# A change to a kernel

A Trainium2 kernel in Tile for eight cores. Each change is traced through the code before it is run; then its result is given, and at the end why.

## The reference

~~~python
import numpy as np
import jax
import jax.numpy as jnp
def _softmax(x, axis=-1):
    return jax.nn.softmax(x, axis=axis)
def _gelu(x):
    return jax.nn.gelu(x, approximate=True)
def _silu(x):
    return jax.nn.silu(x)
def _sigmoid(x):
    return jax.nn.sigmoid(x)
def _layernorm(x, axis=-1, eps=1e-05):
    m = jnp.mean(x, axis=axis, keepdims=True)
    v = jnp.var(x, axis=axis, keepdims=True)
    return (x - m) / jnp.sqrt(v + eps)
def _scatter_add(tgt, idx, src, axis=0):
    return tgt.at[idx].add(src)
def _segment_sum(src, seg, n):
    return jax.ops.segment_sum(src, seg, n)
kernel_name = 'mk_adj_resnorm_d1_adj_r2_cd0312'
def setup_float32(seed: int=0):
    np.random.seed(seed)
    _w = jnp.asarray
    def _rec_inputs():
        import jax
        import jax.numpy as jnp
        _gk = jax.random.key(0)
        x = -0.000929 + 1 * jax.random.normal(jax.random.fold_in(_gk, 1), (2048, 256), jnp.float32)
        _a = jax.random.bernoulli(jax.random.fold_in(_gk, 2), 0.00390625, (2048, 2048))
        _af = _a.astype(jnp.float32)
        _af = _af * jax.random.uniform(jax.random.fold_in(_gk, 3), (2048, 2048), jnp.float32, 0.05, 5.22011)
        adj = _af
        return (x, adj)
    x, adj = _rec_inputs()
    def _L0_gnn_setup():
        import jax, jax.numpy as jnp
        import numpy as np
        N = 1024
        HID = 256
        H = 8
        key = jax.random.key(0)
        ks = jax.random.split(key, 8)
        x = jax.random.normal(ks[0], (N, HID), dtype=jnp.float32)
        sp = jax.random.normal(ks[1], (N, N), dtype=jnp.float32)
        zero_mask = jax.random.uniform(ks[2], (N, N)) < 0.2
        spatial_encoding = jnp.where(zero_mask, 0.0, sp)
        edge_encoding = jax.random.normal(ks[3], (N, N), dtype=jnp.float32)
        s = 1.0 / np.sqrt(HID)
        Wq = jax.random.normal(ks[4], (HID, HID * H), dtype=jnp.float32) * s
        Wk = jax.random.normal(ks[5], (HID, HID * H), dtype=jnp.float32) * s
        Wv = jax.random.normal(ks[6], (HID, HID * H), dtype=jnp.float32) * s
        Wout = jax.random.normal(ks[7], (HID * H, HID), dtype=jnp.float32) * (1.0 / np.sqrt(HID * H))
        return {'x': x, 'spatial_encoding': spatial_encoding, 'edge_encoding': edge_encoding, 'Wq': Wq, 'Wk': Wk, 'Wv': Wv, 'Wout': Wout}
    _L0_gnn_all = _L0_gnn_setup()
    _L0_gnn_in = {k: v for k, v in _L0_gnn_all.items() if k in ('Wq', 'Wk', 'Wv', 'Wout')}
    del _L0_gnn_all
    return {'x': x, 'adj': adj, 'L0_gnn_Wq': _L0_gnn_in['Wq'], 'L0_gnn_Wk': _L0_gnn_in['Wk'], 'L0_gnn_Wv': _L0_gnn_in['Wv'], 'L0_gnn_Wout': _L0_gnn_in['Wout']}
def reference_float32(x, adj, L0_gnn_Wq, L0_gnn_Wk, L0_gnn_Wv, L0_gnn_Wout):
    import jax
    import jax.numpy as jnp
    def _L0_gnn_ref(x, spatial_encoding, edge_encoding, Wq, Wk, Wv, Wout):
        import jax, jax.numpy as jnp
        import numpy as np
        N = 1024
        HID = 256
        H = 8
        n, d = x.shape
        h = Wq.shape[1] // d
        scale = d ** (-0.5)
        q = (x @ Wq).reshape(h, n, d)
        k = (x @ Wk).reshape(h, n, d)
        v = (x @ Wv).reshape(h, n, d)
        a = jnp.einsum('hnd,hmd->hnm', q, k) * scale
        a = a + spatial_encoding + edge_encoding
        mask = spatial_encoding == 0.0
        a = jnp.where(mask, -1000000.0, a)
        a = jax.nn.softmax(a, axis=-1)
        a = jnp.where(mask, 0.0, a)
        out = jnp.einsum('hnm,hmd->hnd', a, v)
        out = out.transpose(1, 0, 2).reshape(n, h * d)
        return out @ Wout
    x = _layernorm(x + _L0_gnn_ref(x, adj, adj, L0_gnn_Wq, L0_gnn_Wk, L0_gnn_Wv, L0_gnn_Wout), axis=-1)
    return x
_drawn_inputs = setup_float32
def setup_float32(seed=0):
    import zlib
    import numpy as np
    out = dict(_drawn_inputs(seed))
    spreads = {}
    factors = {}
    for name, (base, spread) in spreads.items():
        noise = np.random.default_rng([zlib.crc32(name.encode()), seed]).standard_normal(out[name].shape)
        drawn = base * np.exp(spread * noise) if base else spread * noise
        out[name] = jnp.asarray(drawn.astype(out[name].dtype))
    for name, factor in factors.items():
        out[name] = (out[name] * factor).astype(out[name].dtype)
    return out
def setup_inputs():
    return {k: jnp.asarray(v).astype(jnp.bfloat16) for k, v in setup_float32(0).items()}
def reference(**inputs):
    out = reference_float32(**{k: v.astype(jnp.float32) for k, v in inputs.items()})
    return jax.tree.map(lambda v: v.astype(jnp.bfloat16), out)
~~~

## The kernel

This version passes the check below.

~~~python
from contextlib import ExitStack
import concourse.bass as bass
from concourse import mybir
from concourse.masks import make_identity
CORES = ("core_a", "core_b", "hbm")
BF = mybir.dt.bfloat16
F32 = mybir.dt.float32
ALU = mybir.AluOpType
ACTF = mybir.ActivationFunctionType
AX = mybir.AxisListType
PE = mybir.EngineType.PE
DVE = mybir.EngineType.DVE
ACT = mybir.EngineType.Activation
SP = mybir.EngineType.SP
POOL = mybir.EngineType.Pool
SAFE = 34.0
def input_shard_spec():
    return {
        "x": (CORES, None),
    }
def kernel(tc, ins, outs):
    nc = tc.nc
    x, adj = ins["x"], ins["adj"]
    wq, wk, wv, wout = (ins["L0_gnn_W" + n] for n in ("q", "k", "v", "out"))
    out = outs[0]
    BLOCKS = [(0, 0, 4), (1, 0, 4), (2, 0, 4), (3, 0, 3), (3, 3, 1)]
    NB = 4
    with ExitStack() as st:
        const = st.enter_context(tc.sbuf_pool(name="const", bufs=1))
        work = st.enter_context(tc.sbuf_pool(name="work", bufs=2))
        ps = st.enter_context(tc.psum_pool(name="ps", bufs=4))
        pacc = st.enter_context(tc.psum_pool(name="pacc", bufs=1))
        early_stack = ExitStack()
        early = early_stack.enter_context(tc.sbuf_pool(name="early", bufs=1))
        dram = st.enter_context(tc.tile_pool(name="dram", bufs=1, space=bass.MemoryType.DRAM))
        xd = dram.tile([2048, 256], BF, name="xd")
        st.enter_context(tc.manual_schedule(engines={PE, ACT, DVE, SP, POOL}))
        nc.scalar.preload_act_table_set("natural_log_exp_and_others")
        ident = const.tile([128, 128], BF, name="ident")
        make_identity(nc, ident[:])
        xs = early.tile([128, 2, 256], BF, name="xs")
        nc.sync.dma_start(out=xs[:], in_=x.rearrange("(h p) k -> p h k", p=128))
        W = {n: early.tile([128, 2, 2048], BF, name="w" + n) for n in "kqv"}
        wdram = {"k": wk, "q": wq, "v": wv}
        def load_w(n, half, lo=0, hi=1024):
            cols = slice(half * 1024 + lo, half * 1024 + hi)
            nc.sync.dma_start(out=W[n][:, :, cols], in_=wdram[n].rearrange("(h p) c -> p h c", p=128)[:, :, cols])
        adjt = [pool.tile([128, 2048], BF, name=f"adj{t}") for t, pool in enumerate((early, const))]
        def load_adj(t):
            rows = adj[bass.ds(pid * 256 + t * 128, 128), :]
            if t == 0:
                nc.sync.dma_start(out=adjt[0][:], in_=rows)
            else:
                rows = rows.rearrange("(b s q) m -> s b q m", b=2, s=4)
                for s in range(4):
                    nc.sync.dma_start(out=adjt[1][32 * s : 32 * s + 32, :], in_=rows[s])
        load_w("k", 0, 0, 256)
        load_w("k", 0, 256, 1024)
        load_w("k", 1)
        load_w("q", 0)
        pid = nc.sync.partition_id()
        load_w("q", 1)
        load_adj(0)
        load_w("v", 0, 0, 512)
        load_w("v", 0, 512, 1024)
        load_w("v", 1)
        wo = early.tile([128, 2, 256], BF, name="wo")
        nc.sync.dma_start(out=wo[:], in_=wout[bass.ds(pid * 256, 256), :].rearrange("(h p) k -> p h k", p=128))
        load_adj(1)
        xl = const.tile([64, 3, 256], BF, name="xl")
        nc.sync.dma_start(out=xl[:], in_=x[0:192, :].rearrange("(b w) k -> w b k", w=64))
        x64 = const.tile([128, 256], BF, name="x64")
        xsend = const.tile([128, 4, 256], BF, name="xsend")
        zw = early.tile([128, 512], BF, name="zw")
        nc.gpsimd.memset(zw[:], 0.0)
        eps = const.tile([128, 1], F32, name="eps")
        nc.vector.memset(eps[:], 1e-5)
        warm = ps.tile([128, 512], F32, name="warm", tag="s")
        for _ in range(2):
            nc.tensor.matmul(warm[:], zw[:, 0:128], zw[:], start=True, stop=True)
        sel = const.tile([128, 3, 128], BF, name="sel")
        nc.gpsimd.memset(sel[:], 0.0)
        s16 = early.tile([128, 16], BF, name="s16")
        with nc.allow_low_precision(reason="exact 0/1"):
            nc.vector.tensor_reduce(
                out=s16[:], in_=ident[:].rearrange("k (R p) -> k p R", p=16), axis=AX.X, op=ALU.add
            )
        for s in range(3):
            nc.gpsimd.tensor_copy(sel[:, s, 16 * s : 16 * s + 16], s16[:])
        nc.gpsimd.memset(x64[:], 0.0)
        nc.sync.dma_start(out=x64[0:64], in_=x[192:256, :])
        nc.sync.dma_start(out=xsend[64:128], in_=x.rearrange("(t p) k -> p t k", p=64))
        xT = [const.tile([128, 256], BF, name=f"xT{kc}") for kc in range(2)]
        for kc in range(2):
            pt = ps.tile([128, 256], BF, name="pt", tag="s")
            for h in range(2):
                nc.tensor.transpose(pt[:, h * 128 : h * 128 + 128], xs[:, h, kc * 128 : kc * 128 + 128], ident[:])
            if kc == 1:
                nc.scalar.copy(xT[kc][:], pt[:])
            else:
                nc.vector.tensor_copy(xT[kc][:], pt[:])
        wsend = const.tile([128, 2, 16, 64], BF, name="wsend")
        wsend1 = const.tile([128, 4, 512], BF, name="wsend1")
        every = const.tile([128, 2, 8, 16, 64], BF, name="every")
        every1 = const.tile([128, 8, 4, 16, 2, 16], BF, name="every1")
        precv = const.tile([64, 3, 8, 256], BF, name="precv")
        precv3 = const.tile([128, 3, 256], BF, name="precv3")
        precv4 = const.tile([128, 256], BF, name="precv4")
        ylast = const.tile([16, 8, 256], BF, name="ylast")
        yx = const.tile([128, 32, 256], BF, name="yx")
        yall = yx[0:64].rearrange("p (b R) k -> p b R k", b=NB)
        xall = yx[64:128].rearrange("p (R t) k -> p R (t k)", R=8)
        QT = const.tile([128, 2, 16, 8, 16], BF, name="QT")
        KT = const.tile([128, 2, 8, 256], BF, name="KT")
        VT = early.tile([128, 2, 8, 256], BF, name="VT")
        V = const.tile([128, 16, 257], BF, name="V")
        nc.gpsimd.memset(V[:, :, 256:257], 1.0)
        wn, nms = {}, {}
        def gate_dve(t):
            tt = const.tile([128, 2048], BF, name="tt")
            nc.vector.tensor_scalar(tt[:], adjt[t][:], 0.0, -1.0e30, ALU.is_equal, ALU.mult)
            yield
            nc.vector.tensor_tensor(adjt[t][:], tt[:], adjt[t][:], ALU.add)
            yield
            m1 = tt
            nc.vector.tensor_tensor(m1[:, 0:1024], adjt[t][:, 0:1024], adjt[t][:, 1024:2048], ALU.max)
            nc.vector.tensor_tensor(m1[:, 0:512], m1[:, 0:512], m1[:, 512:1024], ALU.max)
            yield
            nc.vector.tensor_tensor(m1[:, 0:256], m1[:, 0:256], m1[:, 256:512], ALU.max)
            mx = work.tile([128, 1], F32, name="mx")
            nc.vector.tensor_reduce(out=mx[:], in_=m1[:, 0:256], axis=AX.X, op=ALU.max)
            nm = nms[t] = work.tile([128, 1], F32, name="nm")
            nc.vector.tensor_scalar(nm[:], mx[:], -5.0e5, -2.0, ALU.max, ALU.mult)
            yield
        def gate_exp(t, g, lo=0, hi=4):
            if (g, lo) == (0, 0):
                wn[t] = [work.tile([128, 4, 256], BF, name=f"wn{i}") for i in range(2)]
            nc.scalar.activation(
                out=wn[t][g][:, lo:hi], in_=adjt[t][:].rearrange("n (r j) -> n j r", j=8)[:, 4 * g + lo : 4 * g + hi, :],
                func=ACTF.Exp, bias=nms[t][:], scale=2.0,
            )
        def gate_transpose_pe():
            pt = ps.tile([128, 8, 128], BF, name="ptw", tag="s")
            for c in range(8):
                nc.tensor.transpose(pt[:, c, :], wn[0][0][:, c // 2, (c % 2) * 128 : (c % 2) * 128 + 128], ident[:])
            nc.scalar.copy(
                wsend[:, :, 0:8, :].rearrange("p b c w -> p c b w"), pt[:].rearrange("p c (b w) -> p c b w", b=2)
            )
        def transpose32(dst, src):
            nc.vector.transpose(
                dst.rearrange("p u c n -> p c u n"), src.rearrange("n j (h u m) -> n (j h) u m", h=2, u=4)
            )
        def gate_transpose_dve():
            w0 = early.tile([128, 4, 8, 32], BF, name="w0")
            for i in range(2):
                transpose32(w0[:, :, 4 * i : 4 * i + 4, :], wn[0][1][:, 2 * i : 2 * i + 2])
            for d in range(4):
                for n in range(4):
                    u = (n + d) % 4
                    nc.gpsimd.tensor_copy(
                        wsend[32 * u : 32 * u + 32, n // 2, 8:16, 32 * (n % 2) : 32 * (n % 2) + 32],
                        w0[32 * n : 32 * n + 32, u],
                    )
        banks = {"n": 0}
        def bank(shape):
            banks["n"] += 1
            if banks["n"] % 2:
                return ps.tile(shape, F32, name="pp", tag="s")
            return pacc.tile(shape, F32, name="pa", tag=f"acc{banks['n'] // 2 % 4}")
        def project(n, j, on_act):
            if n == "q":
                for dc in range(2):
                    pp = bank([128, 256])
                    for kc in range(2):
                        nc.tensor.matmul(
                            pp[:], W[n][:, kc, j * 256 + dc * 128 : j * 256 + dc * 128 + 128], xT[kc][:],
                            start=(kc == 0), stop=(kc == 1),
                        )
                    dst = QT[:, dc].rearrange("d B R (l j) -> d R B l j", j=8)[:, :, :, :, j]
                    src = pp[:].rearrange("d (R B l) -> d R B l", R=8, B=16)
                    if dc == 0 or on_act:
                        nc.scalar.copy(dst, src)
                    else:
                        nc.vector.tensor_copy(dst, src)
                return
            if (n, j) == ("k", 0):
                pps = [bank([128, 256]) for _ in range(2)]
                for kc in range(2):
                    for dc in range(2):
                        nc.tensor.matmul(
                            pps[dc][:], W[n][:, kc, dc * 128 : dc * 128 + 128], xT[kc][:],
                            start=(kc == 0), stop=(kc == 1),
                        )
                nc.scalar.copy(KT[:, 0, 0, :], pps[0][:])
                nc.vector.tensor_copy(KT[:, 1, 0, :], pps[1][:])
                return
            pp = bank([128, 2, 256])
            for dc in range(2):
                for kc in range(2):
                    nc.tensor.matmul(
                        pp[:, dc, :], W[n][:, kc, j * 256 + dc * 128 : j * 256 + dc * 128 + 128], xT[kc][:],
                        start=(kc == 0), stop=(kc == 1),
                    )
            dst = (KT if n == "k" else VT)[:, :, j, :]
            if on_act:
                nc.scalar.copy(dst, pp[:])
            else:
                nc.vector.tensor_copy(dst, pp[:])
        ssq = {"k": W["k"], "q": W["q"]}
        norms = {n: const.tile([128, 2048], BF, name="norm" + n) for n in "kq"}
        sums = const.tile([128, 64], F32, name="sums")
        tops = const.tile([32, 64], F32, name="tops")
        top = const.tile([32, 2], F32, name="top")
        tops_all = const.tile([32, 8, 2], F32, name="tops_all")
        nc.gpsimd.memset(tops[:], 0.0)
        def square(n, dc, eng):
            v = KT[:, dc].rearrange("d j r -> d (j r)") if n == "k" else QT[:, dc].rearrange("d B R q -> d (B R q)")
            eng.tensor_tensor(ssq[n][:, dc], v, v, ALU.mult)
        def add_squares(n, eng):
            eng.tensor_tensor(norms[n][:], ssq[n][:, 0], ssq[n][:, 1], ALU.add)
        def longest(i, n, pool):
            for c in range(4):
                tr = pool.tile([128, 512], BF, name="tr")
                nc.vector.transpose(tr[:], norms[n][:, 512 * c : 512 * c + 512])
                yield
                nc.vector.tensor_reduce(
                    out=sums[:, 16 * c : 16 * c + 16], in_=tr[:].rearrange("p (c i) -> p c i", i=32), axis=AX.X, op=ALU.add
                )
                yield
            for u in range(1, 4):
                nc.vector.tensor_tensor(sums[0:32], sums[0:32], sums[32 * u : 32 * u + 32], ALU.add)
            nc.vector.tensor_reduce(out=tops[:, 32 * i : 32 * i + 1], in_=sums[0:32], axis=AX.X, op=ALU.max)
            yield
        def project_v2(mp, on_act):
            pp = bank([128, 2, 256])
            for h in range(2):
                for dc in range(2):
                    nc.tensor.matmul(
                        pp[:, h, :], VT[:, dc, mp, h * 128 : h * 128 + 128], wo[:, dc, :],
                        start=(dc == 0), stop=(dc == 1),
                    )
            if on_act:
                nc.scalar.copy(V[:, 2 * mp : 2 * mp + 2, 0:256], pp[:])
            else:
                nc.vector.tensor_copy(V[:, 2 * mp : 2 * mp + 2, 0:256], pp[:])
        with tc.collective(
            replica_groups=[list(range(8))], shared_outs=[every[:], every1[:], precv[:], precv3[:], yx[:], precv4[:], ylast[:], tops_all[:]], sems=16
        ) as cc:
            sems = list(cc.sems)
            def send(out_ap, in_ap, acquire, **kw):
                sem = sems.pop(0)
                inc = cc.remote_dma_broadcast_einops(out_ap, in_ap, remote_sem=sem, **kw)
                cc.wait_inc(sem, inc, acquire=[acquire])
            def gather_w(*parts):
                sem, inc, acquire = sems.pop(0), 0, []
                for b, mcs in parts:
                    dst = every[:, b, :, mcs, :]
                    inc += cc.remote_dma_broadcast_einops(
                        dst.rearrange("p R c n -> p R (c n)"), wsend[:, b, mcs, :].rearrange("p c n -> p (c n)"),
                        remote_sem=sem, repeat="R p e -> S p R e",
                    )
                    acquire.append(dst)
                cc.wait_inc(sem, inc, acquire=acquire)
            def guard():
                yield from longest(0, "k", work)
                yield from longest(1, "q", work)
                tt = work.tile([32, 64], F32, name="topst")
                nc.vector.transpose(tt[:], tops[:])
                nc.vector.tensor_reduce(out=top[:], in_=tt[:].rearrange("p (i c) -> p i c", i=2), axis=AX.X, op=ALU.max)
                send(tops_all[:], top[:], tops_all[:], repeat="R p f -> S p R f")
                send(xall, xsend[64:128].rearrange("p t k -> p (t k)"), xall, repeat="R p f -> S p R f")
                yield
            def safe_flag():
                pr = work.tile([32, 8], F32, name="pr")
                nc.vector.tensor_tensor(pr[:], tops_all[:, :, 0], tops_all[:, :, 1], ALU.mult)
                worst = work.tile([32, 1], F32, name="worst")
                nc.vector.tensor_reduce(out=worst[:], in_=pr[:], axis=AX.X, op=ALU.max)
                ok = work.tile([32, 1], mybir.dt.int32, name="ok")
                nc.vector.tensor_scalar(ok[:], worst[:], SAFE * SAFE * 256.0, None, ALU.is_le)
                return ok
            def recompute():
                wbuf = every[:].rearrange("p b R c n -> p (b R c n)")
                wview = {}
                for i, (n, w) in enumerate((("q", wq), ("k", wk), ("v", wv))):
                    wview[n] = wbuf[:, 4096 * i : 4096 * i + 4096].rearrange("p (h c) -> p h c", h=2)
                    nc.scalar.dma_start(out=wview[n], in_=w.rearrange("(h p) c -> p h c", p=128))
                wo_all = wbuf[:, 12288:16384].rearrange("p (g e) -> p g e", g=16)
                nc.scalar.dma_start(out=wo_all, in_=wout.rearrange("(g p) e -> p g e", p=128))
                nc.scalar.dma_start(
                    out=xd.rearrange("(R t p) k -> p (R t) k", R=8, t=4), in_=yx[64:128]
                )
                vt = every1[:].rearrange("p R s c b q -> p (R s c b q)")[:, 0:4096].rearrange("p (c j r) -> p c j r", c=2, j=8)
                with tc.sbuf_pool(name="slow", bufs=1) as slow:
                    yacc = slow.tile([128, 16, 256], F32, name="yacc")
                    nc.vector.memset(yacc[:], 0.0)
                    with tc.For_i(0, 8, 1) as h:
                        xh = slow.tile([128, 2, 256], BF, name="xh")
                        nc.scalar.dma_start(
                            out=xh[:], in_=xd.rearrange("(R h p) k -> R p h k", R=8, h=2)[bass.ds(h, 1)]
                        )
                        xt = slow.tile([128, 2, 256], BF, name="xt")
                        for kc in range(2):
                            pt = ps.tile([128, 256], BF, name="xpt", tag="s")
                            for i in range(2):
                                nc.tensor.transpose(
                                    pt[:, 128 * i : 128 * i + 128], xh[:, i, 128 * kc : 128 * kc + 128], ident[:]
                                )
                            nc.vector.tensor_copy(xt[:, kc], pt[:])
                        with tc.For_i(0, 8, 1) as j:
                            for n in "qkv":
                                for dc in range(2):
                                    pp = ps.tile([128, 256], F32, name="spp", tag="s")
                                    for kc in range(2):
                                        nc.tensor.matmul(
                                            pp[:], wview[n][:, kc, bass.ds(j * 256 + dc * 128, 128)], xt[:, kc],
                                            start=(kc == 0), stop=(kc == 1),
                                        )
                                    if n == "q":
                                        nc.vector.tensor_copy(
                                            QT[:, dc].rearrange("d B R (l j) -> d R B l j", j=8)[:, :, :, :, bass.ds(j, 1)],
                                            pp[:].rearrange("d (R B l o) -> d R B l o", R=8, B=16, o=1),
                                        )
                                    else:
                                        nc.vector.tensor_copy(
                                            (KT[:] if n == "k" else vt)[:, dc, bass.ds(j, 1), :],
                                            pp[:].rearrange("d (o r) -> d o r", o=1),
                                        )
                        with tc.For_i(0, 16, 1) as mc:
                            pp = ps.tile([128, 256], F32, name="spp2", tag="s")
                            for dc in range(2):
                                nc.tensor.matmul(
                                    pp[:], vt[:, dc].rearrange("d j r -> d (j r)")[:, bass.ds(mc * 128, 128)],
                                    wo_all[:, bass.ds(h * 2 + dc, 1)].rearrange("d o e -> d (o e)"),
                                    start=(dc == 0), stop=(dc == 1),
                                )
                            nc.vector.tensor_copy(
                                V[:, bass.ds(mc, 1), 0:256], pp[:].rearrange("m (o e) -> m o e", o=1)
                            )
                        with tc.For_i(0, 16, 1) as B:
                            at = slow.tile([128, 2048], BF, name="at")
                            nc.scalar.dma_start(
                                out=at[:], in_=adj.rearrange("(R B q) m -> B R q m", R=8, B=16)[bass.ds(B, 1)]
                            )
                            atj = at[:].rearrange("n (r j) -> n j r", j=8)
                            a = slow.tile([128, 8, 256], F32, name="a")
                            with tc.For_i(0, 4, 1) as g:
                                sp = ps.tile([128, 2, 256], F32, name="ssp", tag="s")
                                for dc in range(2):
                                    nc.tensor.matmul(
                                        sp[:], QT[:, dc, bass.ds(B, 1)].rearrange("d o R q -> d (o R q)"),
                                        KT[:, dc, bass.ds(g * 2, 2), :], start=(dc == 0), stop=(dc == 1),
                                    )
                                nc.vector.tensor_scalar(a[:, bass.ds(g * 2, 2), :], sp[:], 1.0 / 16.0, None, ALU.mult)
                            nc.vector.scalar_tensor_tensor(a[:], atj, 2.0, a[:], ALU.mult, ALU.add)
                            mk = slow.tile([128, 8, 256], BF, name="mk")
                            nc.vector.tensor_scalar(mk[:], atj, 0.0, None, ALU.not_equal)
                            nc.vector.tensor_tensor(a[:], a[:], mk[:], ALU.mult)
                            nc.vector.tensor_scalar(mk[:], atj, 0.0, -1.0e6, ALU.is_equal, ALU.mult)
                            nc.vector.tensor_tensor(a[:], a[:], mk[:], ALU.add)
                            am = slow.tile([128, 1], F32, name="am")
                            nc.vector.tensor_reduce(out=am[:], in_=a[:], axis=AX.XY, op=ALU.max, negate=True)
                            nc.scalar.activation(out=a[:], in_=a[:], func=ACTF.Exp, bias=am[:], scale=1.0)
                            nc.vector.tensor_scalar(mk[:], atj, 0.0, None, ALU.not_equal)
                            nc.vector.tensor_tensor(
                                at[:], a[:].rearrange("n j r -> n (j r)"), mk[:].rearrange("n j r -> n (j r)"), ALU.mult
                            )
                            gt = slow.tile([128, 16, 128], BF, name="gt")
                            with tc.For_i(0, 16, 1) as mc:
                                pt = ps.tile([128, 128], BF, name="spt", tag="s")
                                nc.tensor.transpose(pt[:], at[:, bass.ds(mc * 128, 128)], ident[:])
                                nc.vector.tensor_copy(gt[:, bass.ds(mc, 1)], pt[:].rearrange("m (o n) -> m o n", o=1))
                            acc = ps.tile([128, 257], F32, name="sacc", tag="s")
                            for mc in range(16):
                                nc.tensor.matmul(acc[:], gt[:, mc], V[:, mc, :], start=(mc == 0), stop=(mc == 15))
                            rr = slow.tile([128, 1], F32, name="srr")
                            nc.vector.tensor_scalar(rr[:], acc[:, 256:257], 1e-30, None, ALU.max)
                            nc.vector.reciprocal(rr[:], rr[:])
                            yb = yacc[:, bass.ds(B, 1)].rearrange("n o e -> n (o e)")
                            nc.vector.scalar_tensor_tensor(yb, acc[:, 0:256], rr[:], yb, ALU.mult, ALU.add)
                    with tc.For_i(0, 16, 1) as B:
                        xr = slow.tile([128, 256], BF, name="xr")
                        nc.scalar.dma_start(out=xr[:], in_=xd.rearrange("(R B q) k -> B R q k", R=8, B=16)[bass.ds(B, 1)])
                        y = slow.tile([128, 256], F32, name="ys")
                        nc.vector.tensor_tensor(y[:], yacc[:, bass.ds(B, 1)].rearrange("n o e -> n (o e)"), xr[:], ALU.add)
                        o = slow.tile([128, 256], BF, name="os")
                        for _ in layernorm(y[:], 128, o[:]):
                            pass
                        nc.scalar.dma_start(out=out.rearrange("(R B q) k -> B R q k", R=8, B=16)[bass.ds(B, 1)], in_=o[:])
            def statistics(y, rows):
                stt = work.tile([128, 6], F32, name="stt")
                nc.vector.bn_stats(stt[0:rows], y)
                mv = work.tile([128, 2], F32, name="mv")
                nc.vector.bn_aggr(mv[0:rows], stt[0:rows])
                return mv
            def inverse_root(mv, rows):
                ri = work.tile([128, 1], F32, name="ri")
                nc.scalar.activation(out=ri[0:rows], in_=mv[0:rows, 1:2], func=ACTF.Ln, bias=eps[0:rows], scale=1.0)
                nc.scalar.activation(out=ri[0:rows], in_=ri[0:rows], func=ACTF.Exp, scale=-0.5)
                return ri
            def layernorm(y, rows, dst):
                mv = statistics(y, rows)
                yield
                ri = inverse_root(mv, rows)
                yield
                nc.vector.tensor_scalar(dst, y, mv[0:rows, 0:1], ri[0:rows], ALU.subtract, ALU.mult)
            for j in range(8):
                project("k", j, j % 2 == 0)
            square("k", 1, nc.gpsimd)
            for j in range(2):
                project("q", j, False)
            square("k", 0, nc.vector)
            for _ in gate_dve(0):
                pass
            for j in range(2, 8):
                project("q", j, True)
            square("q", 1, nc.gpsimd)
            for j in range(8):
                project("v", j, j < 4)
                if j == 3:
                    gate_exp(0, 0)
                    gate_exp(0, 1)
            square("q", 0, nc.vector)
            add_squares("k", nc.gpsimd)
            g1 = gate_dve(1)
            for mp in range(8):
                project_v2(mp, mp != 1)
                if mp == 1:
                    gate_transpose_pe()
                    gather_w((0, slice(0, 8)))
                    add_squares("q", nc.vector)
                if mp == 2:
                    gate_transpose_dve()
                    gather_w((0, slice(8, 16)))
                    gather_w((1, slice(0, 16)))
            early_stack.close()
            late_stack = st.enter_context(ExitStack())
            loop = late_stack.enter_context(tc.sbuf_pool(name="loop", bufs=6, reuse_waits="tile"))
            late = late_stack.enter_context(tc.sbuf_pool(name="late", bufs=1, reuse_waits="tile"))
            psend = late.tile([128, 15, 256], BF, name="psend")
            plast = late.tile([128, 256], BF, name="plast")
            ysend = late.tile([64, NB, 256], BF, name="ysend")
            items = []
            for bi, (b, s0, ns) in enumerate(BLOCKS):
                per = 512 // (128 * ns) if ns in (1, 2, 4) else 1
                for m0 in range(0, 16, per):
                    items.append((bi, list(range(m0, m0 + per))))
            es, ptiles, accs = {}, {}, {}
            def scores(k):
                bi, mcs = items[k]
                b, s0, ns = BLOCKS[bi]
                n = 128 * ns
                sp = ps.tile([128, len(mcs), n], F32, name="sp", tag="s")
                for i, mc in enumerate(mcs):
                    for dc in range(2):
                        nc.tensor.matmul(
                            sp[:, i, :], KT[:, dc, mc // 2, (mc % 2) * 128 : (mc % 2) * 128 + 128],
                            QT[:, dc, 4 * b + s0 : 4 * b + s0 + ns].rearrange("d B R q -> d (B R q)"),
                            start=(dc == 0), stop=(dc == 1),
                        )
                e = es[k] = loop.tile([128, len(mcs), n], BF, name="e")
                nc.scalar.activation(out=e[:], in_=sp[:], func=ACTF.Exp, scale=1.0 / 16.0)
            def gate(k):
                bi, mcs = items[k]
                b, s0, ns = BLOCKS[bi]
                e = es.pop(k)
                p = ptiles[k] = loop.tile([128, len(mcs), ns, 8, 16], BF, name="p")
                if ns > 1:
                    for i, mc in enumerate(mcs):
                        if b < 2:
                            w = every[:, b, :, mc, 16 * s0 : 16 * (s0 + ns)].rearrange("m R (s q) -> m s R q", s=ns)
                        else:
                            w = every1[:, :, s0 : s0 + ns, mc, b - 2, :].rearrange("m R s q -> m s R q")
                        nc.vector.tensor_tensor(
                            p[:, i], e[:, i].rearrange("m (s R q) -> m s R q", s=ns, R=8), w, ALU.mult,
                        )
                else:
                    nc.vector.tensor_tensor(
                        p[:, :, 0], e[:].rearrange("m c (R q) -> m c R q", R=8),
                        every1[:, :, s0, mcs[0] : mcs[-1] + 1, b - 2, :].rearrange("m R c q -> m c R q"), ALU.mult,
                    )
            def attend(k, lo=0, prev=()):
                bi, mcs = items[k]
                b, s0, ns = BLOCKS[bi]
                cols = slice(0, 257) if bi < 4 else slice(128 - lo, 257 - 129 * (lo // 128))
                p = ptiles[k]
                if mcs[0] == 0:
                    for s in range(ns):
                        if lo == 0:
                            accs[bi, s, lo] = pacc.tile([128, cols.stop - cols.start], F32, name=f"acc{s0 + s}")
                        else:
                            accs[bi, s, lo] = ps.tile([128, cols.stop - cols.start], F32, name="accb", tag="s")
                todo = [(mc, i, s, p) for i, mc in enumerate(mcs) for s in range(ns)]
                todo += [(mc, i, s, ptiles[l]) for l in prev for i, mc in enumerate(items[l][1]) for s in range(ns)]
                if prev:
                    todo.sort(key=lambda t: (t[2], t[0]))
                for mc, i, s, pk in todo:
                    nc.tensor.matmul(
                        accs[bi, s, lo][:], pk[:, i, s].rearrange("m R q -> m (R q)"), V[:, mc, cols],
                        start=(mc == 0), stop=(mc == 15),
                    )
            rlast = late.tile([128, 1], F32, name="rlast")
            def finish_last(lo):
                acc = accs[4, 0, lo]
                cols = slice(128 - lo, 256 - lo)
                if lo == 0:
                    nc.vector.tensor_scalar(rlast[:], acc[:, 128:129], 1e-30, None, ALU.max)
                    nc.vector.reciprocal(rlast[:], rlast[:])
                    nc.vector.tensor_scalar(plast[:, cols], acc[:, 0:128], rlast[:], None, ALU.mult)
                else:
                    nc.scalar.activation(out=plast[:, cols], in_=acc[:], func=ACTF.Copy, scale=rlast[:])
                    send(precv4[:], plast[:], precv4[:], rearrange="R (S p) e -> S (R p) e")
            def finish(bi):
                b, s0, ns = BLOCKS[bi]
                B0 = 4 * b + s0
                rr = work.tile([128, 4], F32, name="rr")
                def denom(i):
                    nc.vector.tensor_scalar(rr[:, i : i + 1], accs[bi, i, 0][:, 256:257], 1e-30, None, ALU.max)
                def inverse(i, e):
                    nc.vector.reciprocal(rr[:, i:e], rr[:, i:e])
                def evict(i, on_act):
                    dst, src = psend[:, B0 + i, :], accs[bi, i, 0][:, 0:256]
                    if on_act:
                        nc.scalar.activation(out=dst, in_=src, func=ACTF.Copy, scale=rr[:, i : i + 1])
                    else:
                        nc.vector.tensor_scalar(dst, src, rr[:, i : i + 1], None, ALU.mult)
                denom(0)
                denom(1)
                inverse(0, 2)
                evict(1, True)
                denom(2)
                if bi < 2:
                    denom(3)
                    inverse(2, 4)
                    evict(2, True)
                    evict(0, False)
                else:
                    inverse(2, 3)
                    evict(2, bi == 2)
                    evict(0, False)
                if bi == 2:
                    denom(3)
                    inverse(3, 4)
                if bi < 3:
                    evict(3, False)
                if bi < 3:
                    send(
                        precv[:, bi], psend[:, B0 : B0 + ns], precv[:, bi], rearrange="R (S p) s d -> S (s p) R d",
                    )
                else:
                    send(
                        precv3[:].rearrange("p s d -> p (s d)"),
                        psend[:, B0 : B0 + ns].rearrange("p s d -> p (s d)"),
                        precv3[:], rearrange="R (S p) e -> S (R p) e",
                    )
            def own_rows():
                ys = {}
                def add(b, c):
                    if c == 0:
                        ys[b] = work.tile([64, 256], F32, name="y")
                    cs = slice(64 * c, 64 * c + 64)
                    nc.vector.tensor_reduce(
                        out=ys[b][:, cs], in_=precv[:, b, :, cs].rearrange("w R d -> w d R"), axis=AX.X, op=ALU.add
                    )
                add(0, 0)
                yield
                for b in range(3):
                    for c in range(1, 4):
                        add(b, c)
                        yield
                    nc.vector.tensor_tensor(ys[b][:], ys[b][:], xl[:, b, :], ALU.add)
                    norm = layernorm(ys[b][:], 64, ysend[0:64, b, :])
                    next(norm)
                    yield
                    next(norm)
                    if b < 2:
                        add(b + 1, 0)
                    yield
                    next(norm, None)
                    send(
                        yall[:, b], ysend[:, b, :], yall[:, b], repeat="R p f -> S p R f",
                    )
                    nc.sync.dma_start(
                        out=out.rearrange("(R b w) d -> b w R d", R=8, b=NB)[b], in_=yall[:, b]
                    )
                    yield
            last_of, first_of = {}, {}
            for k, (bi, _) in enumerate(items):
                first_of.setdefault(bi, k)
                last_of[bi] = k
            ahead = {"s": 0, "g": 0}
            def scores_to(k):
                while ahead["s"] < min(k, len(items) - 1) + 1:
                    scores(ahead["s"])
                    ahead["s"] += 1
            def gates_to(k):
                while ahead["g"] < min(k, len(items) - 1) + 1:
                    gate(ahead["g"])
                    ahead["g"] += 1
            side = own_rows()
            scores_to(0)
            next(g1)
            next(g1)
            scores_to(5)
            def second_tile():
                yield from g1
                wt = late.tile([128, 4, 16, 32], BF, name="wt")
                for step in range(5):
                    if step < 4:
                        gate_exp(1, step // 2, 2 * (step % 2), 2 * (step % 2) + 2)
                    if step >= 1:
                        g, i = (step - 1) // 2, (step - 1) % 2
                        transpose32(wt[:, :, 8 * g + 4 * i : 8 * g + 4 * i + 4, :], wn[1][g][:, 2 * i : 2 * i + 2])
                    if step < 4:
                        yield
                def quadrant(u, s):
                    return wsend1[32 * u : 32 * u + 32, s], wt[32 * s : 32 * s + 32, u].rearrange("m c n -> m (c n)")
                for d in range(4):
                    for s in range(4):
                        (nc.vector if d % 2 else nc.gpsimd).tensor_copy(*quadrant((s + d) % 4, s))
                        if d % 2 and s % 2:
                            yield
                send(
                    every1[:].rearrange("p R s c b q -> p R (s c b q)"), wsend1[:].rearrange("p s e -> p (s e)"),
                    every1[:], repeat="R p e -> S p R e",
                )
            tile1 = second_tile()
            lengths = guard()
            for k in range(len(items)):
                bi = items[k][0]
                boundary = 0 < bi < 4 and k == first_of[bi]
                if k >= 1:
                    next(tile1, None)
                scores_to(k + 4 if boundary or k == last_of[3] - 2 else min(k + 3, last_of[3] + 2) if k <= last_of[3] else k + 3)
                if k != last_of[bi]:
                    gates_to(k + 3)
                if first_of[1] < k < last_of[1] - 2 or first_of[2] + 1 < k < last_of[2] - 2:
                    next(lengths, None)
                if k == last_of[3] - 4:
                    ok = safe_flag()
                if k == last_of[3]:
                    gates_to(k + 2)
                    attend(k, prev=(k - 1,))
                elif bi < 3 and k == last_of[bi]:
                    attend(k, prev=(k - 1,))
                elif not (bi < 4 and k == last_of[bi] - 1) and bi < 4:
                    attend(k)
                if k == last_of[bi] and bi < 4:
                    finish(bi)
                if 2 <= bi < 4 and 2 <= k - first_of[bi] and k < last_of[bi] - 2:
                    next(side, None)
            for i, lo in ((0, 0), (1, 0), (0, 128), (1, 128), (2, 0), (3, 0), (2, 128), (3, 128)):
                attend(first_of[4] + i, lo)
            finish_last(0)
            finish_last(128)
            ysl = late.tile([16, 256], BF, name="ysl")
            outv = out.rearrange("(R b w) d -> b w R d", R=8, b=NB)[3]
            tails = [
                (48, 0, [(sel[:, i, :], precv3[:, i, :]) for i in range(3)], ysend[0:48, 3, :], yall[0:48, 3],
                 outv[0:48]),
                (16, 48, [(sel[:, 0, 0:80], precv4[:])], ysl[:], ylast[:], outv[48:64]),
            ]
            rs = []
            for _ in tails:
                rs.append(ps.tile([128, 256], F32, name="rs", tag="s"))
            for i, (rows, first, parts, dst, recv, _) in enumerate(tails):
                nc.tensor.matmul(rs[i][0 : 128 - first], ident[:, first:128], x64[:], start=True, stop=False)
                for n, (w, part) in enumerate(parts):
                    nc.tensor.matmul(rs[i][0 : 128 - first], w, part, start=False, stop=(n == len(parts) - 1))
                mv = statistics(rs[i][0:rows], rows)
                yc = late.tile([64, 256], F32, name=f"yc{i}")
                nc.vector.tensor_scalar(yc[0:rows], rs[i][0:rows], mv[0:rows, 0:1], None, ALU.subtract)
                ri = inverse_root(mv, rows)
                nact = 256 if i == 0 else 80
                nc.scalar.activation(out=dst[:, 0:nact], in_=yc[0:rows, 0:nact], func=ACTF.Copy, scale=ri[0:rows])
                if nact < 256:
                    nc.vector.tensor_scalar(dst[:, nact:256], yc[0:rows, nact:256], ri[0:rows], None, ALU.mult)
                send(recv, dst, recv, repeat="R p f -> S p R f")
            for _, _, _, _, recv, o in tails:
                nc.sync.dma_start(out=o, in_=recv)
            late_stack.close()
            safe = nc.values_load(ok[0:1], min_val=0, max_val=1)
            with tc.If(safe == 0):
                recompute()
~~~

## The check

Each version is built for the chip and then run in the instruction-level simulator with its race detector on. The run must end, and the outputs must be finite and agree with the reference within bounds. A version can fail by a data race, a semaphore race, a deadlock, NaN or inf, wrong values, a read of memory that it has not written, or a refusal by the build. The simulator fills memory that was never written with NaN and refuses most reads of bytes that still belong to an earlier tile. Tile gives a tile its slot at its first write; tiles of one tag take their slots in the order in which the code first writes them, while other ready work may be reordered; a deadlock over slots is found when the kernel is built.

## Change 1, to the kernel above

~~~diff
--- before.py
+++ after.py
@@ -553,27 +553,19 @@
                         precv3[:], rearrange="R (S p) e -> S (R p) e",
                     )
             def own_rows():
-                ys = {}
-                def add(b, c):
-                    if c == 0:
-                        ys[b] = work.tile([64, 256], F32, name="y")
-                    cs = slice(64 * c, 64 * c + 64)
-                    nc.vector.tensor_reduce(
-                        out=ys[b][:, cs], in_=precv[:, b, :, cs].rearrange("w R d -> w d R"), axis=AX.X, op=ALU.add
-                    )
-                add(0, 0)
-                yield
                 for b in range(3):
-                    for c in range(1, 4):
-                        add(b, c)
+                    h4 = late.tile([64, 4, 256], F32, name="h4")
+                    y = work.tile([64, 256], F32, name="y")
+                    nc.gpsimd.tensor_tensor(h4[:], precv[:, b, 0:4], precv[:, b, 4:8], ALU.add)
+                    nc.gpsimd.tensor_tensor(h4[:, 0:2], h4[:, 0:2], h4[:, 2:4], ALU.add)
+                    nc.gpsimd.tensor_tensor(y[:], h4[:, 0], h4[:, 1], ALU.add)
+                    nc.gpsimd.tensor_tensor(y[:], y[:], xl[:, b, :], ALU.add)
+                    for _ in range(4):
                         yield
-                    nc.vector.tensor_tensor(ys[b][:], ys[b][:], xl[:, b, :], ALU.add)
-                    norm = layernorm(ys[b][:], 64, ysend[0:64, b, :])
+                    norm = layernorm(y[:], 64, ysend[0:64, b, :])
                     next(norm)
                     yield
                     next(norm)
-                    if b < 2:
-                        add(b + 1, 0)
                     yield
                     next(norm, None)
                     send(
~~~

### Trace

1. Hunk by hunk (one hunk, inside `own_rows`).
 - Removed: dictionary `ys`, helper `add` (DVE `tensor_reduce` over eight senders, 64 columns at a time), the priming `add(0, 0)` with its yield, three yields per block, the DVE add of `xl`, and the early `add(b + 1, 0)`.
 - Added: `h4`, [64, 4, 256] F32, in pool `late` (bufs=1), and `y` in `work` (tag "y", bufs=2, same shape as before).
 - Added: four Pool `tensor_tensor` adds per block reading `precv[:, b]` and `xl[:, b, :]`, then four yields.
 - Unchanged: `layernorm`, both `next(norm)` calls, `send` of `yall`, the output DMA. No PSUM bank and no explicit semaphore is named.

2. Arithmetic and shapes. `precv` is [64, 3, 8, 256].
 - The first add takes senders 0..3 plus 4..7, each [64, 4, 256], into `h4[:]` of the same shape.
 - The second takes `h4[:, 0:2]` plus `h4[:, 2:4]`, each [64, 2, 256], into `h4[:, 0:2]`. Output and first input coincide exactly, while the second input is disjoint, so no element is read after being overwritten by another.
 - The third gives `h4[:, 0] + h4[:, 1]`, [64, 256], into `y[:]`. The fourth adds `xl[:, b, :]`, [64, 256].
 All eight senders enter once: 0+4, 1+5, 2+6, 3+7, then (0,4,2,6) and (1,5,3,7), then both. The residual is added once, as in the removed line. Intermediates are F32, so rounding moves only in the last F32 bits.

3. Are the operands legal on Pool? Every operand is SBUF: `precv`, `xl` in `const`, `h4` in `late`, `y` in `work`. The GPSIMD prohibition on PSUM is therefore not met. All begin at partition 0 and span 64. The access patterns take partitions from dim 0 and at most two free dims. Outputs are F32, so no low-precision accumulation is claimed. The fourth add mixes F32 and BF inputs. The Trainium skill describes the ordinary elementwise path as computing in fp32, with the special case reserved for all-32-bit-integer operands; it does not state a rule against mixed float inputs. A small residual doubt stays on that builder check.

4. Does consecutive Pool work expose stale data? The Trainium skill's GPSIMD engine reference warns that consecutive Pool instructions do not synchronise different Q7 cores. Here core k handles partitions 16k to 16k+15 in every add, and all inputs and outputs share partitions 0..63, so cores 0..3 each reread only their own lanes. Moreover `h4` and `y` are tracked tiles, and read-after-write dependencies on them receive semaphores. The in-place fourth add is covered by the same tracking.

5. Cross-engine edges. `nc.vector.bn_stats(stt[0:rows], y)` now reads Pool output instead of DVE output. `y` is the same tile object, so the Pool-to-DVE edge is a tracked dependency. The final `tensor_scalar(dst, y, ...)` also reads it on DVE. For b=2, `y` takes the slot of b=0; its first write is the third Pool add, which must follow the DVE reads of the b=0 tile. Those DVE reads are written by side step 7, before the b=2 Pool adds at step 15. No cycle arises there.

6. `h4` has a single slot used three times. The b=1 first write must follow the last reader of b=0, namely the third Pool add of b=0, earlier on the same queue. The release precedes the reuse in program order, so the slot is obtainable.

7. Generator timing by hand. `side` is advanced when `2 <= bi < 4 and 2 <= k - first_of[bi] and k < last_of[bi] - 2`. Blocks 2 and 3 both have 16 items (ns=4 gives per=1; ns=3 also gives per=1), so offsets 2..12 give 11 calls each, 22 in total.
 - New yields per b: 4 + 1 + 1 + 1 = 7, so 21 in all. Call 1 issues the b=0 adds; call 5 statistics; call 6 the inverse root; call 7 the last normalise, `send` and DMA.
 - Call 8 issues the b=1 adds, still in block 2 (offset 9). Calls 12, 13, 14 fall at block 3 offsets 2, 3, 4; call 14 sends.
 - Call 15 issues the b=2 adds; call 21 sends the last `yall`; call 22 ends the generator under the `None` default.
 Does anything remain unissued? No: the third send falls one call before the supply ends, so `yall[:, 2]` is written and DMAed out.

8. Is each `precv` block sent before its reader is written? Blocks 0 and 1 are sent by `finish(0)` and `finish(1)`, before block 2 begins. Block 2 is sent by `finish(2)` at the last item of block 2, before call 12, and its reader is at call 15. `cc.wait_inc(sem, inc, acquire=[acquire])` names `precv[:, bi]` as acquired, so the Pool read of that region is downstream of it in program order. The engine that carries that wait lies in code not printed.

9. Can the Pool queue now deadlock across cores? Suppose the remote sends are also issued from Pool. A Pool add of block b then blocks until all peers have sent block b; every peer's send of block b precedes that peer's own block b add on its queue. The send needs DVE and ACT evictions, written earlier still, and no earlier DVE step needs a later Pool add. The `tops_all` and `xall` sends (19th `lengths` step, block 2 offset 8) sit after the b=0 adds, and those adds need only block 0 sends. `second_tile` finishes its Pool copies within block 0's items, well before call 1. No cycle closes.

10. Semaphore pops: three in `gather_w`, `tops_all`, `xall`, `every1`, three `precv`, `precv3`, three `yall`, `precv4`, two tails, making 16 for `sems=16`. The diff neither adds nor removes one, and every core runs the same order, so matching stays intact.

11. Space. `early` held 24576 bytes for `W`, 8192 for `VT`, 4096 for `adj0`, about 5 KiB of small tiles: roughly 42000. After it closes, `loop` uses 6 × 2048 = 12288 and `late` about 17 KiB, now plus 4096 for `h4`: about 33 KiB. The later peak stays beneath the earlier one. `slow` opens only after `late_stack.close()`, so `h4` is absent there.
 `h4` overlays old `early` bytes; are those users finished? Its Pool write comes long after the projection work, and the pool's reuse waits cover the former owners.

12. `ysend[0:64, b, :]` is written once per b by DVE and sent, as before. Removing the prefetched `add(b + 1, 0)` takes away no wait, since its readers went with it. DVE and Pool sharing a port pair costs time only.

13. Weighing. No certain or possible fault was established. The riskiest new access is the Pool read of `precv[:, b, 0:4]` and `precv[:, b, 4:8]`, closed by `cc.wait_inc(sem, inc, acquire=[acquire])` from `finish`, written before the read for every b. Next is the mixed-dtype Pool add, a build doubt only. The forecast is that the build succeeds and the run ends with matching outputs.

Verdict before the run: it passes the check (chance of passing: 87 in 100).

### Result

The version passed the check.

## Why change 1 passed

A near version gave wrong values:

~~~text
AssertionError: relative error 4.999996e-01 > 2e-2
assert 0.4999996380262879 < 0.02
~~~

From that version to this one:

~~~diff
--- before.py
+++ after.py
@@ -561,5 +561,5 @@
                     nc.gpsimd.tensor_tensor(y[:], h4[:, 0], h4[:, 1], ALU.add)
                     nc.gpsimd.tensor_tensor(y[:], y[:], xl[:, b, :], ALU.add)
-                    for _ in range(6):
+                    for _ in range(4):
                         yield
                     norm = layernorm(y[:], 64, ysend[0:64, b, :])
~~~

Moving the sums to Pool could most easily break the generator's length. `side` advances only under `2 <= bi < 4 and 2 <= k - first_of[bi] and k < last_of[bi] - 2`. Blocks 2 and 3 have 16 items each, so offsets 2 to 12 give 11 calls each, 22 in all, and nothing drains the rest. With `for _ in range(4)` a block takes 4+3 = 7 yields; the three sends come at calls 7, 14 and 21.

With `range(6)` a block takes 9: sends at calls 9 and 18, and the third would need call 27. Its `send` and output DMA are then never issued, so 512 of the 2048 rows stay unwritten. Layer-normed rows have nearly equal norms; if the error is a norm ratio and those rows read as zero, it is sqrt(1/4) = 0.5. The message says 4.999996e-01, which fits. That `own_rows` never writes the rows follows from the code; that `recompute()` under `tc.If(safe == 0)` does not run, the norm ratio and the zeros are assumed. The rule comes from the code: a Python generator issues only what its calls reach.

The new Pool reads are ordered too: `cc.wait_inc(sem, inc, acquire=[acquire])` holds this core's later reads of `precv[:, bi]` until the count arrives, whichever engine reads.

The trace in hindsight. Step 7 decided it, with 22 calls against 21 yields and the third send at call 21. The counts in steps 9, 10 and 11 also hold: the 19th `lengths` call falls at block 2 offset 8, there are 16 semaphore pops, and `h4` takes 4096 bytes. Step 8 left the engine of the wait to unprinted code, and step 9 supposed the sends issue from Pool; `wait_inc` by default holds no engine, so the Pool read itself waits. The pass settles the mixed F32 and BF add of step 3 for the builder and the simulator; no chip run is shown.

To carry over. When a change alters the yields of a side generator advanced from a guarded loop, count the calls the guard allows against the call that issues the last send and store, since unreached work is dropped without an error.
